# A change to a kernel

A Trainium2 kernel in raw Bass. Each change is traced through the code before it is run; then its result is given, and at the end why.

## The kernel

This version passes the check below. Parts that the changes do not touch are left out, as marked.

~~~python
import concourse.bass as bass
from concourse import mybir
from contextlib import ExitStack
F32 = mybir.dt.float32
BF16 = mybir.dt.bfloat16
FP16 = mybir.dt.float16
I32 = mybir.dt.int32
ALU = mybir.AluOpType
ACT = mybir.ActivationFunctionType
AX = mybir.AxisListType
RMAX = bass.bass_isa.ReduceOp.max
P = 128
F = 512
FC = F // P
H = 8
D = F // H
DE = D + 1
PP, PM = 3, 2
VP, VALW = PP * DE, (PP + PM) * DE
GSCALE = 2.0 ** 4
MSCALE = 2.0 ** 8
SLOPE = 0.2
EPS = 1e-5
BIG = float(2 ** 60)
IB = 1024
KB = IB // P
IB1 = 512
G = 2
LG = 4
RS, RM = 8, 4
BANKS = 8
def build(nc, x, adj, W, a_src, a_dst, W_self, b_self, W_nb, b_nb, W_comb, b_comb, out):
    N = x.shape[0]
    NT = N // P
    NB = N // IB
    NB1 = N // IB1
    NG = NT // G
    NL = NT // LG
    JQ = N // 4
    TQ = JQ // P
    TI = IB1 // P
    CB = TQ * TI * P // 1024
    def dram(name, shape, dt):
        return nc.dram_tensor(name, shape, dt, kind="Internal").ap()
    maskT = dram("maskT_dram", (N, N), BF16)
    diag_raw = dram("diag_dram", (P, NT, P), BF16)
    s_rows = dram("s_rows_dram", (NB, H, IB), F32)
    vals = dram("vals_dram", (H, P, NT, VALW), BF16)
    attn = dram("attn_dram", (NB, H, P, KB * D), F32)
    x1_self = dram("x1_self_dram", (NT, P, 2, F), F32)
    w1_dram = dram("w1_dram", (P, 2 * FC * F + F), F32)
    whole = ExitStack()
    with whole:
        def sem(name):
            return whole.enter_context(nc.semaphore(name))
        def sb(ctx, name, shape, dt):
            return ctx.enter_context(nc.sbuf_tensor(name, shape, dt))
        PS = whole.enter_context(nc.psum_tensor("PS", [P, BANKS, 512], F32))
# ... lines 59 to 62 left out
        d_s = sb(whole, "d_s", [P, NT, 2 * H], F32)
        deg = sb(whole, "deg", [P, NT], F32)
        rdeg = sb(whole, "rdeg", [P, NT], F32)
        a_i = sb(whole, "a_i", [P, H, NT], F32)
        c_i = sb(whole, "c_i", [P, H, NT], F32)
        bias_j = sb(whole, "bias_j", [P, NB, H, NT], F32)
        front = ExitStack()
        XH = sb(front, "XH", [P, NT, F], F32)
        with ExitStack() as ctx:
            Wl = sb(ctx, "Wl", [P, FC, F], F32)
            WT = sb(ctx, "WT", [P, FC, F], F32)
            Wa = sb(ctx, "Wa", [P, FC, 2 * H], F32)
            a_blk = sb(ctx, "a_blk", [P, FC, 2 * H], F32)
            rstd = sb(ctx, "rstd", [P, NT], F32)
# ... lines 77 to 91 left out
            XP = 4
# ... lines 93 to 109 left out
                def _(sp):
                    sp.dma_start(Wl[:], W.rearrange("(c p) f -> p c f", p=P)).then_inc(w_in, 16)
                    n = NT // XP
                    for i in range(XP):
                        sp.dma_start(XH[:, i * n:(i + 1) * n, :],
                                     x[i * n * P:(i + 1) * n * P, :].rearrange("(t p) f -> p t f", p=P)).then_inc(x_in[i], 16)
                    for half in range(2):
                        sp.wait_ge(dg_cast, half)
                        sp.dma_start(dg_in[:], diagonal(adj, half * (NT // 2), NT // 2)).then_inc(dg_ld, 16)
                    with sp.Fori(0, NB1) as b:
                        for q in range(4):
                            sp.wait_ge(mask_ready, b * 4 + q + 1)
                            sp.dma_start(adj_in[:, q % 2],
                                         adj[bass.ds(b * IB1, IB1), q * JQ:(q + 1) * JQ].rearrange("(t p) c -> p t c", p=P)
                                         ).then_inc(adj_ld[q % 2], 16)
                @block.gpsimd
                def _(pool):
                    nc.gpsimd.memset(a_blk[:], 0.0).then_inc(a_cleared, 1)
                    nc.gpsimd.memset(identf[:], 0.0).then_inc(ident_set, 1)
                    nc.gpsimd.memset(identb[:], 0.0).then_inc(ident_set, 1)
                    pool.wait_ge(ident_set, 2)
                    for m in (identf, identb):
                        nc.gpsimd.affine_select(out=m[:], in_=m[:], compare_op=ALU.not_equal, fill=1.0, base=0,
                                                pattern=[[-1, P]], channel_multiplier=1).then_inc(ident_set, 1)
                    pool.wait_ge(dg_copied, 2)
                    pool.dma_start(diag_raw, dg_T[:]).then_inc(dg_out, 16)
                    for i in range(2):
                        pool.wait_ge(stage_out[i], 16 * 2 * NB1 + 16)
                    pool.dma_start(diagonal(maskT, 0, NT), dg_0[:]).then_inc(dg_out, 16)
                    pool.wait_ge(dg_out, 32)
# ... lines 140 to 293 left out
                            for k in range(FC):
                                nc.tensor.matmul(PS[:, B_H, :], h0T[:, q % 2, k, :], WT[:, k, :], start=k == 0, stop=k == FC - 1)
                            for k in range(FC):
                                last = nc.tensor.matmul(PS[:, B_DS, 0:2 * H], h0T[:, q % 2, k, :], Wa[:, k, :],
                                                        start=k == 0, stop=k == FC - 1)
                            last.then_inc(h_ps, 1)
        with ExitStack() as ctx:
            bp = sb(ctx, "bp", [P, H, NT], F32)
            bm = sb(ctx, "bm", [P, H, NT], F32)
            dc = sb(ctx, "dc", [P, H, NT], F32)
            t_i = sb(ctx, "t_i", [P, H, NT], F32)
            lk = sb(ctx, "lk", [P, H, NT], F32)
            dmax = sb(ctx, "dmax", [P, H], F32)
            dall = sb(ctx, "dall", [P, H], F32)
            s_T = sb(ctx, "s_T", [NT, H, P], F32)
            val = sb(ctx, "val", [P, 2, 2, NT, DE], F32)
            parts = sb(ctx, "parts", [P, 2, NT, VALW], BF16)
            Wp = sb(ctx, "Wp", [P, FC, F], F32)
            WpT = sb(ctx, "WpT", [P, FC, F], F32)
            Wc = sb(ctx, "Wc", [P, FC, F], F32)
            fused = sb(ctx, "fused", [P, 2 * FC + 1, F], F32)
            bcol = sb(ctx, "bcol", [P, 2 * FC], F32)
            bwide = sb(ctx, "bwide", [P, 2 * FC, P], F32)
            bc_row = sb(ctx, "bc_row", [P, F], F32)
            dmax_ready, dall_ready, small, exp_done, sT_ps, sT_ready, s_out = (
                sem(n) for n in ("dmax_ready", "dall_ready", "small", "exp_done", "sT_ps", "sT_ready", "s_out"))
            val_ready, hi_ready, rest_ready, mid_ready, minus_ready, plus_ready = (
                sem(n) for n in ("val_ready", "hi_ready", "rest_ready", "mid_ready", "minus_ready", "plus_ready"))
            parts_out = [sem(f"parts_out{i}") for i in range(2)]
            b_in, wide, fused_ps, fused_copied, fused_out = (sem(n) for n in ("b_in", "wide", "fused_ps", "fused_copied", "fused_out"))
            wp_in = [sem(f"wp_in{i}") for i in range(2)]
            wc_in = [sem(f"wc_in{i}") for i in range(2)]
            B_W, B_BIAS = 2, 7
            d_v = d_s[:, :, 0:H].rearrange("p t h -> p h t")
            s_v = d_s[:, :, H:2 * H].rearrange("p t h -> p h t")
            dall_b = dall[:].unsqueeze(2).to_broadcast([P, H, NT])
# ... lines 330 to 332 left out
            with nc.Block() as block:
                @block.sync
                def _(sp):
                    for e in range(2):
                        sp.sem_inc(parts_out[e], 16)
                    sp.dma_start(Wp[:], W_self.rearrange("(c p) f -> p c f", p=P)).then_inc(wp_in[0], 16)
                    sp.dma_start(Wc[:], W_comb[0:F, :].rearrange("(c p) f -> p c f", p=P)).then_inc(wc_in[0], 16)
                    sp.wait_ge(sT_ready, 1)
                    for b in range(NB):
                        sp.dma_start(s_rows[b].rearrange("h (k p) -> k h p", p=P), s_T[b * KB:(b + 1) * KB]).then_inc(s_out, 16)
                    for h in range(H):
                        if h == 1:
                            sp.wait_ge(fused_ps, 1)
                            sp.dma_start(Wp[:], W_nb.rearrange("(c p) f -> p c f", p=P)).then_inc(wp_in[1], 16)
                        if h == 3:
                            sp.wait_ge(fused_ps, 2)
                            sp.dma_start(Wc[:], W_comb[F:2 * F, :].rearrange("(c p) f -> p c f", p=P)).then_inc(wc_in[1], 16)
                        sp.wait_ge(minus_ready, h + 1)
                        sp.wait_ge(plus_ready, h + 3)
                        sp.dma_start(vals[h], parts[:, h % 2]).then_inc(parts_out[h % 2], 16)
                    sp.wait_ge(wide, 2)
                    sp.dma_start(w1_dram, fused[:].rearrange("p k f -> p (k f)")).then_inc(fused_out, 16)
                    for e in range(2):
                        sp.wait_ge(parts_out[e], 16 + 16 * (H // 2))
                    sp.wait_ge(s_out, 16 * NB)
                    sp.wait_ge(fused_out, 16)
                @block.gpsimd
                def _(pool):
                    with nc.allow_non_contiguous_dma(reason="bias columns"):
                        pool.dma_start(bcol[:, 0:FC], b_self.rearrange("(c p) -> p c", p=P)).then_inc(b_in, 16)
                        pool.dma_start(bcol[:, FC:], b_nb.rearrange("(c p) -> p c", p=P)).then_inc(b_in, 16)
                    pool.dma_start(bc_row[:], b_comb.rearrange("(o f) -> o f", o=1).to_broadcast([P, F])).then_inc(b_in, 16)
                    pool.wait_ge(dmax_ready, 1)
                    nc.gpsimd.partition_all_reduce(dall[:], dmax[:], P, RMAX).then_inc(dall_ready, 1)
                    pool.wait_ge(b_in, 48)
                    nc.gpsimd.tensor_copy(bwide[:], bcol[:].unsqueeze(2).to_broadcast([P, 2 * FC, P])).then_inc(wide, 1)
                    pool.sem_inc(plus_ready, 2)
                    with pool.Fori(0, H // 2) as hp:
                        for e in range(2):
                            pool.wait_ge(mid_ready, hp * 2 + e + 1)
                            nc.gpsimd.tensor_tensor(part(e, 2), val[:, e, 0], part(e, 1), ALU.subtract).then_inc(plus_ready, 1)
                @block.tensor
                def _(pe):
                    for h in range(H):
                        last = nc.tensor.transpose(PS[0:NT, h // 4, (h % 4) * P:(h % 4 + 1) * P], d_s[:, :, H + h], identf[:])
                    last.then_inc(sT_ps, 1)
                    for i in range(2):
                        pe.wait_ge(wp_in[i], 16)
                        if i:
                            pe.wait_ge(fused_copied, 2)
                        for k in range(FC):
                            for c in range(FC):
                                last = nc.tensor.transpose(PS[:, B_W + k, c * P:(c + 1) * P], Wp[:, c, k * P:(k + 1) * P], identf[:])
                        last.then_inc(fused_ps, 1)
                        pe.wait_ge(wc_in[i], 16)
                        pe.wait_ge(wide, 1)
                        for c in range(FC):
                            nc.tensor.matmul(PS[:, B_BIAS, :], bwide[:, i * FC + c, :], Wc[:, c, :],
                                             start=i == 0 and c == 0, stop=i == 1 and c == FC - 1)
                        pe.wait_ge(fused_copied, 2 * i + 1)
                        for k in range(FC):
                            for c in range(FC):
                                last = nc.tensor.matmul(PS[:, B_W + k, :], WpT[:, c, k * P:(k + 1) * P], Wc[:, c, :],
                                                        start=c == 0, stop=c == FC - 1)
                        last.then_inc(fused_ps, 1)
# ... lines 398 to 445 left out
                def _(act):
                    def copied(dst, b0, banks, done):
                        act.wait_ge(fused_ps, done)
                        nc.scalar.activation(dst, PS[:, b0:b0 + banks, :], ACT.Copy).then_inc(fused_copied, 1)
                    act.wait_ge(small, 1)
                    nc.scalar.activation(bp[:], dc[:], ACT.Exp).then_inc(exp_done, 1)
                    nc.scalar.activation(bm[:], dc[:], ACT.Exp, scale=SLOPE).then_inc(exp_done, 1)
                    act.wait_ge(small, 5)
                    nc.scalar.activation(a_i[:], a_i[:], ACT.Exp).then_inc(exp_done, 1)
                    nc.scalar.activation(c_i[:], c_i[:], ACT.Exp).then_inc(exp_done, 1)
                    for hp in range(H // 2):
                        def hi(e, s):
                            act.wait_ge(val_ready, hp * 4 + e * 2 + s + 1)
                            nc.scalar.activation(part(e, s * PP), val[:, e, s], ACT.Copy).then_inc(hi_ready, 1)
                        def mid(e):
                            act.wait_ge(rest_ready, hp * 2 + e + 1)
                            nc.scalar.activation(part(e, 1), val[:, e, 0], ACT.Copy).then_inc(mid_ready, 1)
                        act.wait_ge(parts_out[0], (hp + 1) * 16)
                        hi(0, 0)
                        hi(0, 1)
                        mid(0)
                        act.wait_ge(parts_out[1], (hp + 1) * 16)
                        hi(1, 0)
                        hi(1, 1)
                        mid(1)
                        i = hp // 2
                        if hp % 2 == 0:
                            copied(WpT[:], B_W, FC, 2 * i + 1)
                        else:
                            copied(fused[:, i * FC:(i + 1) * FC, :], B_W, FC, 2 * i + 2)
                    copied(fused[:, 2 * FC, :].unsqueeze(1), B_BIAS, 1, 4)
        front.close()
        R = NB * H
        with ExitStack() as ctx:
            mt = sb(ctx, "mt", [P, NT, IB], BF16)
            vt = sb(ctx, "vt", [P, NT, VALW], BF16)
            srow = sb(ctx, "srow", [P, 2, IB], F32)
            stp = sb(ctx, "stp", [P, RS, G, IB], BF16)
            mp = sb(ctx, "mp", [P, RM, G, IB], BF16)
            mm = sb(ctx, "mm", [P, RM, G, IB], BF16)
            acc = sb(ctx, "acc", [P, KB, PP + PM, DE], F32)
            whole_s = sb(ctx, "whole_s", [P, KB, 2, DE], F32)
            joined = sb(ctx, "joined", [P, KB, DE], F32)
            rden = sb(ctx, "rden", [P, KB], F32)
            minus1 = sb(ctx, "minus1", [P, KB], F32)
            o_sb = sb(ctx, "o_sb", [P, KB, D], F32)
            mt_ld = [sem(f"mt_ld{i}") for i in range(2)]
            vt_ld = [sem(f"vt_ld{i}") for i in range(2)]
            srow_ld, srow_used, step_ready, mp_ready, mm_ready, bank_done, acc_ready, acc_free, join, o_out, set_up = (
                sem(n) for n in ("srow_ld", "srow_used", "step_ready", "mp_ready", "mm_ready", "bank_done",
                                 "acc_ready", "acc_free", "join", "o_out", "set_up"))
            ROUND = NG * KB
            JOIN = 7
            bias_f = bias_j[:].rearrange("p b h t -> p (b h t)")
            with nc.Block() as block:
                @block.sync
                def _(sp):
                    def load_srow(b, h):
                        r = b * H + h
                        sp.wait_ge(srow_ld, (r + 1) * 16)
                        sp.wait_ge(srow_used, r + 1)
                        sp.dma_start(srow[:, bass.ds(r % 2, 1)].rearrange("p o i -> p (o i)"),
                                     s_rows[bass.ds(b, 1), bass.ds(h, 1)].rearrange("o q i -> (o q) i").to_broadcast([P, IB])
                                     ).then_inc(srow_ld, 16)
                    def load_groups(b, h, with_mask):
                        r = b * H + h
                        for l in range(NL):
                            js = slice(l * LG, (l + 1) * LG)
                            sp.wait_ge(bank_done, r * ROUND + (l + 1) * (LG // G) * KB)
                            sp.wait_ge(vt_ld[l % 2], (r * (NL // 2) + l // 2 + 1) * 16)
                            sp.dma_start(vt[:, js, :], vals[bass.ds(h, 1), :, js, :].rearrange("o p t c -> (o p) t c")
                                         ).then_inc(vt_ld[l % 2], 16)
                            if with_mask:
                                sp.wait_ge(mt_ld[l % 2], (b * (NL // 2) + l // 2 + 1) * 16)
                                sp.dma_start(mt[:, js, :], maskT[l * LG * P:(l + 1) * LG * P, bass.ds(b * IB, IB)]
                                             .rearrange("(t p) i -> p t i", p=P)).then_inc(mt_ld[l % 2], 16)
                    for ld in (srow_ld, *vt_ld, *mt_ld):
                        sp.sem_inc(ld, 16)
                    with sp.Fori(0, NB) as b:
                        load_srow(b, 0)
                        load_groups(b, 0, True)
                        with sp.Fori(1, H) as h:
                            load_srow(b, h)
                            load_groups(b, h, False)
                @block.scalar
                def _(act):
                    act.sem_inc(srow_used, 2)
                    act.sem_inc(acc_ready, KB)
                    def steps(r, c):
                        for u in range(RS):
                            act.wait_ge(mp_ready, r * NG + c * RS + u + 1)
                            for j in range(G):
                                last = nc.scalar.activation(stp[:, u, j, :], srow[:, bass.ds(r % 2, 1)].rearrange("p o i -> p (o i)"),
                                                            ACT.Relu, bias=bias_f[:, bass.ds(r * NT + c * (RS * G) + u * G + j, 1)])
                            last.then_inc(step_ready, 1)
                    def copy_out(r):
                        act.wait_ge(acc_free, r + 1)
                        for k in range(KB):
                            act.wait_ge(bank_done, (r + 2) * ROUND - KB + k + 1)
                            nc.scalar.activation(acc[:, k].rearrange("p q c -> p (q c)"), PS[:, k, 0:VALW],
                                                 ACT.Copy).then_inc(acc_ready, 1)
                    def store(r):
                        act.wait_ge(join, (r + 1) * JOIN)
                        act.dma_start(attn.rearrange("b h p c -> (b h) p c")[bass.ds(r, 1)].rearrange("o p c -> (o p) c"),
                                      o_sb[:].rearrange("p k c -> p (k c)")).then_inc(o_out, 16)
                    act.sem_inc(o_out, 16)
                    act.wait_ge(srow_ld, 32)
                    steps(0, 0)
                    with act.Fori(1, NG // RS) as c:
                        steps(0, c)
                    with act.Fori(1, R) as r:
                        act.wait_ge(srow_ld, (r + 2) * 16)
                        steps(r, 0)
                        act.wait_ge(step_ready, r * NG)
                        act.sem_inc(srow_used, 1)
                        copy_out(r - 1)
                        with act.Fori(1, NG // RS) as c:
                            steps(r, c)
                        store(r - 1)
                    copy_out(R - 1)
                    store(R - 1)
                    act.wait_ge(o_out, (R + 1) * 16)
                @block.vector
                def _(dve):
                    dve.sem_inc(mp_ready, RS)
                    with dve.Fori(0, NB) as b:
                        with dve.Fori(0, H) as h:
                            with dve.Fori(0, NG // RS) as c:
                                def group(u):
                                    return (b * H + h) * NG + c * RS + u, mt[:, bass.ds(c * (RS * G) + u * G, G), :]
                                def plus(u):
                                    n, m_ = group(u)
                                    l = u * G // LG
                                    dve.wait_ge(step_ready, n + 1)
                                    dve.wait_ge(mt_ld[l % 2], (b * (NL // 2) + c * (RS * G // LG // 2) + l // 2 + 2) * 16)
                                    dve.wait_ge(bank_done, ROUND - (RM - 1) * KB + n * KB)
                                    nc.vector.tensor_tensor(mp[:, u % RM], stp[:, u], m_, ALU.min).then_inc(mp_ready, 1)
                                def minus(u):
                                    n, m_ = group(u)
                                    dve.wait_ge(mp_ready, n + RS + 1)
                                    nc.vector.tensor_tensor(mm[:, u % RM], m_, mp[:, u % RM], ALU.subtract).then_inc(mm_ready, 1)
                                for u in range(0, RS, 2):
                                    plus(u)
                                    plus(u + 1)
                                    minus(u)
                                    minus(u + 1)
# ... lines 592 to 616 left out
                def _(pool):
                    nc.gpsimd.memset(minus1[:], -1.0).then_inc(set_up, 1)
                    pool.wait_ge(set_up, 1)
                    pool.sem_inc(acc_free, 1)
# ... lines 621 to 637 left out
                            pool.wait_ge(o_out, (r + 1) * 16)
                            step(7, nc.gpsimd.tensor_tensor(o_sb[:], joined[:, :, 0:D], rden[:].unsqueeze(2).to_broadcast([P, KB, D]),
                                                            ALU.mult))
        layer1 = ExitStack()
        gh = sb(layer1, "gh", [P, NT, F], FP16)
        gl = sb(layer1, "gl", [P, NT, F], FP16)
        m1a = sb(layer1, "m1a", [P, NT, IB1], BF16)
        m1_ld = [whole.enter_context(nc.semaphore(f"m1_ld{i}")) for i in range(2)]
        m1_dg = [whole.enter_context(nc.semaphore(f"m1_dg{i}")) for i in range(2)]
        def load_mask(sp, m1_, e, b, count):
            sp.dma_start(m1_[:], maskT[:, bass.ds(b * IB1, IB1)].rearrange("(t p) i -> p t i", p=P)).then_inc(m1_ld[e], 16)
            sp.wait_ge(m1_ld[e], count * 16)
            for ti in range(TI):
                sp.dma_start(m1_[:, bass.ds(b * TI + ti, 1), ti * P:(ti + 1) * P],
                             diag_raw[:, bass.ds(b * TI + ti, 1), :]).then_inc(m1_dg[e], 16)
        with ExitStack() as ctx:
            x1 = sb(ctx, "x1", [P, 2, KB, F], F32)
            at = sb(ctx, "at", [P, 2, H, KB, D], F32)
            w1 = sb(ctx, "w1", [P, 2 * FC * F + F], F32)
            wsc = w1[:, 0:FC * F].rearrange("p (k f) -> p k f", k=FC)
            wnc = w1[:, FC * F:2 * FC * F].rearrange("p (k f) -> p k f", k=FC)
            bias_row = w1[:, 2 * FC * F:]
            h1 = sb(ctx, "h1", [P, 2, F], F32)
            h1T = sb(ctx, "h1T", [P, 2, FC, P], F32)
            sf = sb(ctx, "sf", [P, 2, F], F32)
            stats1 = sb(ctx, "stats1", [P, KB, 6], F32)
            mv1 = sb(ctx, "mv1", [P, KB, 2], F32)
            ve1, sd1, tmp1 = (sb(ctx, n, [P, KB], F32) for n in ("ve1", "sd1", "tmp1"))
            gate = sb(ctx, "gate", [P, 1], F32)
            rstd1 = sb(ctx, "rstd1", [P, 2, KB], F32)
            nmr1 = sb(ctx, "nmr1", [P, 2, KB], F32)
            in_ld = [sem(f"in_ld{i}") for i in range(2)]
            w1_ld, x1_ready, st1, sd1_ready, ln_ready, h1_ready, hT_ps, hT_ready, both_ps, self_ready, gh_ready, gl_ready = (
                sem(n) for n in ("w1_ld", "x1_ready", "st1", "sd1_ready", "ln_ready", "h1_ready", "hT_ps", "hT_ready",
                                 "both_ps", "self_ready", "gh_ready", "gl_ready"))
            x1_out = [sem(f"x1_out{i}") for i in range(2)]
            sf_out = [sem(f"sf_out{i}") for i in range(2)]
            LN = 7
            PAIR = 2 * KB
            NPAIR = NB // 2
            with nc.Block() as block:
                @block.sync
                def _(sp):
                    def load(b, e):
                        sp.dma_start(x1[:, e], x[bass.ds(b * IB, IB), :].rearrange("(k p) f -> p k f", p=P)).then_inc(in_ld[e], 16)
                        sp.dma_start(at[:, e].rearrange("p h k d -> p h (k d)"),
                                     attn[bass.ds(b, 1)].rearrange("o h p c -> (o p) h c")).then_inc(in_ld[e], 16)
                    def store(b, bp, e):
                        sp.wait_ge(x1_ready, (b + 1) * KB)
                        sp.dma_start(x1_self[bass.ds(b * KB, KB), :, 0, :].rearrange("k p f -> p k f"), x1[:, e]).then_inc(x1_out[e], 16)
                        for k in range(KB):
                            sp.wait_ge(self_ready, 2 + b * KB + k + 1)
                            sp.dma_start(x1_self[bass.ds(b * KB + k, 1), :, 1, :].rearrange("o p f -> (o p) f"),
                                         sf[:, k % 2]).then_inc(sf_out[k % 2], 16)
                        sp.wait_ge(x1_out[e], (bp + 2) * 16)
                    for e in range(2):
                        sp.sem_inc(x1_out[e], 16)
                        sp.sem_inc(sf_out[e], 16)
                    load(0, 0)
                    sp.dma_start(w1[:], w1_dram).then_inc(w1_ld, 16)
                    load(1, 1)
                    load_mask(sp, m1a, 0, 0, 1)
                    with sp.Fori(0, NPAIR - 1) as bp:
                        for e in range(2):
                            store(bp * 2 + e, bp, e)
                            load(bp * 2 + e + 2, e)
                    for e in range(2):
                        store(NB - 2 + e, NPAIR - 1, e)
                    for e in range(2):
                        sp.wait_ge(sf_out[e], 16 * NT // 2 + 16)
                @block.vector
                def _(dve):
                    def residual(b, bp, e, k):
                        if k == 0:
                            dve.wait_ge(in_ld[e], (bp + 1) * 32)
                        nc.vector.tensor_tensor(x1[:, e, k].rearrange("p (h d) -> p h d", d=D),
                                                x1[:, e, k].rearrange("p (h d) -> p h d", d=D),
                                                at[:, e, :, k, :], ALU.add).then_inc(x1_ready, 1)
                        dve.wait_ge(x1_ready, b * KB + k + 1)
                        nc.vector.bn_stats(stats1[:, k], x1[:, e, k]).then_inc(st1, 1)
                    def coefficients(b, e):
                        dve.wait_ge(st1, b * 2 * KB + KB)
                        nc.vector.memset(gate[:], 0.0)
                        for k in range(KB):
                            nc.vector.bn_aggr(mv1[:, k], stats1[:, k]).then_inc(st1, 1)
                        dve.wait_ge(st1, (b + 1) * 2 * KB)
                        def ln(n, ins):
                            ins.then_inc(ln_ready, 1)
                            dve.wait_ge(ln_ready, b * LN + n)
                        ln(1, nc.vector.tensor_scalar(ve1[:], mv1[:, :, 1], EPS, None, ALU.add))
                        dve.wait_ge(sd1_ready, b + 1)
                        ln(2, nc.vector.reciprocal(rstd1[:, e], sd1[:]))
                        ln(3, nc.vector.tensor_tensor(tmp1[:], rstd1[:, e], rstd1[:, e], ALU.mult))
# ... lines 731 to 735 left out
                    def products_out(b, k):
                        t = b * KB + k
                        dve.wait_ge(both_ps, t + 3)
                        dve.wait_ge(sf_out[k % 2], (b * (KB // 2) + k // 2 + 1) * 16)
                        nc.vector.tensor_tensor(sf[:, k % 2], PS[:, 2 + k % 2, :], bias_row, ALU.add).then_inc(self_ready, 1)
                        dve.wait_ge(gh_ready, t + 1)
                        nc.vector.scalar_tensor_tensor(out=gl[:, bass.ds(t, 1)].rearrange("p o f -> p (o f)"), in0=PS[:, 4 + k % 2, :],
                                                       scalar=GSCALE, in1=gh[:, bass.ds(t, 1)].rearrange("p o f -> p (o f)"),
                                                       op0=ALU.mult, op1=ALU.subtract).then_inc(gl_ready, 1)
                    def tiles(b, bp, e, ahead):
                        for k in range(KB):
                            if ahead and k < KB // 2:
                                residual(b + 1, bp + e, 1 - e, 2 * k)
                                residual(b + 1, bp + e, 1 - e, 2 * k + 1)
                            if ahead and k == KB // 2:
                                coefficients(b + 1, 1 - e)
                            products_out(b, k)
                    dve.sem_inc(self_ready, 2)
                    dve.sem_inc(gl_ready, 2)
                    for k in range(KB):
                        residual(0, 0, 0, k)
                    coefficients(0, 0)
                    dve.wait_ge(w1_ld, 16)
                    with dve.Fori(0, NPAIR - 1) as bp:
                        tiles(bp * 2, bp, 0, True)
                        tiles(bp * 2 + 1, bp, 1, True)
                    tiles(NB - 2, NPAIR - 1, 0, True)
                    tiles(NB - 1, NPAIR - 1, 1, False)
                @block.scalar
                def _(act):
                    def root(b):
                        act.wait_ge(ln_ready, b * LN + 1)
                        nc.scalar.activation(sd1[:], ve1[:], ACT.Sqrt).then_inc(sd1_ready, 1)
                    def normalise(t, p):
                        e, k = p // KB, p % KB
                        act.wait_ge(hT_ps, t + 1)
                        nc.scalar.activation(h1[:, k % 2], x1[:, e, k], ACT.Relu, bias=nmr1[:, e, k:k + 1],
                                             scale=rstd1[:, e, k:k + 1]).then_inc(h1_ready, 1)
                    def transposed(t, p):
                        act.wait_ge(hT_ps, t + 3)
                        act.wait_ge(both_ps, t + 1)
                        nc.scalar.activation(h1T[:, p % 2], PS[:, p % 2, :].rearrange("p (k c) -> p k c", k=FC), ACT.Copy).then_inc(hT_ready, 1)
                    def high(t, p):
                        act.wait_ge(both_ps, t + 3)
                        nc.scalar.activation(gh[:, bass.ds(t, 1)].rearrange("p o f -> p (o f)"), PS[:, 4 + p % 2, :], ACT.Copy,
                                             scale=GSCALE).then_inc(gh_ready, 1)
                    def tiles(bp, last):
                        t0 = bp * PAIR
                        for p in range(PAIR):
                            if p == KB // 2 + 1:
                                root(bp * 2 + 1)
                                act.wait_ge(ln_ready, (bp * 2 + 2) * LN)
                            if p == KB + KB // 2 + 1 and not last:
                                root(bp * 2 + 2)
                                act.wait_ge(ln_ready, (bp * 2 + 3) * LN)
                            if p > 0:
                                high(t0 + p - 1, p - 1)
                            if p < PAIR - 1 or not last:
                                transposed(t0 + p + 1, p + 1)
                            if p < PAIR - 2 or not last:
                                normalise(t0 + p + 2, (p + 2) % PAIR)
                        high(t0 + PAIR - 1, PAIR - 1)
                    root(0)
                    act.wait_ge(ln_ready, LN)
                    act.sem_inc(hT_ready, 2)
                    normalise(0, 0)
# ... lines 802 to 807 left out
                def _(pe):
                    def transposes(t, k):
                        pe.wait_ge(h1_ready, t + 1)
                        pe.wait_ge(hT_ready, t + 1)
                        for c in range(FC):
                            last = nc.tensor.transpose(PS[:, k % 2, c * P:(c + 1) * P], h1[:, k % 2, c * P:(c + 1) * P], identf[:])
                        last.then_inc(hT_ps, 1)
                    def products(t, k):
                        pe.wait_ge(hT_ready, t + 3)
                        pe.wait_ge(self_ready, t + 1)
                        pe.wait_ge(gl_ready, t + 1)
                        for w_, bank in ((wsc, 2), (wnc, 4)):
                            for c in range(FC):
                                last = nc.tensor.matmul(PS[:, bank + k % 2, :], h1T[:, k % 2, c, :], w_[:, c, :], start=c == 0, stop=c == FC - 1)
                        last.then_inc(both_ps, 1)
                    pe.sem_inc(hT_ps, 2)
                    pe.sem_inc(both_ps, 2)
                    pe.wait_ge(w1_ld, 16)
                    transposes(0, 0)
                    with pe.Fori(0, NB - 1) as b:
                        for k in range(KB):
                            transposes(b * KB + k + 1, k + 1)
                            products(b * KB + k, k)
                    for k in range(KB):
                        t = (NB - 1) * KB + k
                        if k < KB - 1:
                            transposes(t + 1, k + 1)
                        products(t, k)
        with ExitStack() as ctx:
            m1b = sb(ctx, "m1b", [P, NT, IB1], BF16)
            xs = sb(ctx, "xs", [P, 4, 2, F], F32)
            y = sb(ctx, "y", [P, F], F32)
            fin = sb(ctx, "fin", [P, 2, F], F32)
            xs_ld = [sem(f"xs_ld{i}") for i in range(TI)]
            fin_out = [sem(f"fin_out{i}") for i in range(2)]
            sum_ps, y_ready, fin_ready = (sem(n) for n in ("sum_ps", "y_ready", "fin_ready"))
            JL = 4
            with nc.Block() as block:
                @block.sync
                def _(sp):
                    load_mask(sp, m1b, 1, 1, 1)
                    with sp.Fori(0, NB1 // 2 - 1) as bp:
                        for e, m1_ in enumerate((m1a, m1b)):
                            sp.wait_ge(sum_ps, (bp * 2 + e + 1) * TI)
                            load_mask(sp, m1_, e, bp * 2 + 2 + e, bp + 2)
                @block.gpsimd
                def _(pool):
                    with pool.Fori(0, NB1) as b:
                        for ti in range(TI):
                            pool.wait_ge(fin_ready, b * TI + ti + 1)
                            pool.dma_start(xs[:, ti].rearrange("p s f -> p (s f)"),
                                           x1_self[bass.ds(b * TI + ti, 1)].rearrange("o p s f -> (o p) (s f)")).then_inc(xs_ld[ti], 16)
                @block.tensor
                def _(pe):
                    with pe.Fori(0, NB1 // 2) as bp:
                        for e, m1_ in enumerate((m1a, m1b)):
                            pe.wait_ge(m1_dg[e], (bp + 1) * 16 * TI)
                            for ti in range(TI):
                                pe.wait_ge(y_ready, (bp * 2 + e) * TI + ti + 1)
                                def tiles(j0, first, last_):
                                    for j in range(JL):
                                        for g_ in (gh, gl):
                                            ins = nc.tensor.matmul(
                                                PS[:, ti, :], m1_[:, bass.ds(j0 + j, 1), ti * P:(ti + 1) * P].rearrange("p o c -> p (o c)"),
                                                g_[:, bass.ds(j0 + j, 1), :].rearrange("p o c -> p (o c)"),
                                                start=first and j == 0 and g_ is gh, stop=last_ and j == JL - 1 and g_ is gl)
                                    return ins
                                tiles(0, True, False)
                                with pe.Fori(JL, NT - JL, JL) as j0:
                                    tiles(j0, False, False)
                                tiles(NT - JL, False, True).then_inc(sum_ps, 1)
                @block.vector
                def _(dve):
                    dve.sem_inc(fin_ready, TI)
                    dve.sem_inc(y_ready, TI)
                    with dve.Fori(0, NB1) as b:
                        for ti in range(TI):
                            t = b * TI + ti
                            dve.wait_ge(xs_ld[ti], (b + 1) * 16)
                            dve.wait_ge(fin_ready, t + TI)
                            dve.wait_ge(sum_ps, t + 1)
                            nc.vector.scalar_tensor_tensor(out=y[:], in0=PS[:, ti, :], scalar=rdeg[:, bass.ds(t, 1)],
                                                           in1=xs[:, ti, 1, :], op0=ALU.mult, op1=ALU.add).then_inc(y_ready, 1)
                            dve.wait_ge(y_ready, t + TI + 1)
                            dve.wait_ge(fin_out[ti % 2], (b * (TI // 2) + ti // 2 + 1) * 16)
                            nc.vector.scalar_tensor_tensor(out=fin[:, ti % 2], in0=y[:], scalar=0.0, in1=xs[:, ti, 0, :],
                                                           op0=ALU.max, op1=ALU.add).then_inc(fin_ready, 1)
                @block.scalar
                def _(act):
                    for e in range(2):
                        act.sem_inc(fin_out[e], 16)
                    with act.Fori(0, NB1) as b:
                        for ti in range(TI):
                            t = b * TI + ti
                            act.wait_ge(fin_ready, t + TI + 1)
                            act.dma_start(out[bass.ds(t * P, P), :], fin[:, ti % 2]).then_inc(fin_out[ti % 2], 16)
                    for e in range(2):
                        act.wait_ge(fin_out[e], NT // 2 * 16 + 16)
        layer1.close()
_INS = ["x", "adj", "L0_gnn_W", "L0_gnn_a_src", "L0_gnn_a_dst", "L1_gnn_W_self", "L1_gnn_b_self",
        "L1_gnn_W_nb", "L1_gnn_b_nb", "L1_gnn_W_comb", "L1_gnn_b_comb"]
def kernel(**inputs):
# ... lines 910 to 915 left out
    for name in _INS:
        a = _np.ascontiguousarray(inputs[name])
        arrays[f"in_{name}_dram"] = a
        args.append(nc.dram_tensor(f"in_{name}_dram", a.shape, _mybir.dt.from_np(a.dtype), kind="ExternalInput").ap())
    out = nc.dram_tensor("out_0_dram", inputs["x"].shape, _mybir.dt.float32, kind="ExternalOutput").ap()
# ... lines 921 to 924 left out
~~~

## The check

Each version is built for the chip and then run in the instruction-level simulator with its race detector on. The run must end, and the outputs must be finite and agree with the reference within bounds. A version can fail by a data race, a semaphore race, a deadlock, NaN or inf, wrong values, a read of memory that it has not written, or a refusal by the build. The simulator fills memory that was never written with NaN and refuses most reads of bytes that still belong to an earlier tile.

## Change 1, to the kernel above

~~~diff
--- before.py
+++ after.py
@@ -48,7 +48,6 @@
     vals = dram("vals_dram", (H, P, NT, VALW), BF16)
     attn = dram("attn_dram", (NB, H, P, KB * D), F32)
     x1_self = dram("x1_self_dram", (NT, P, 2, F), F32)
-    w1_dram = dram("w1_dram", (P, 2 * FC * F + F), F32)
     whole = ExitStack()
     with whole:
         def sem(name):
@@ -66,8 +65,11 @@
         a_i = sb(whole, "a_i", [P, H, NT], F32)
         c_i = sb(whole, "c_i", [P, H, NT], F32)
         bias_j = sb(whole, "bias_j", [P, NB, H, NT], F32)
-        front = ExitStack()
-        XH = sb(front, "XH", [P, NT, F], F32)
+        region = sb(whole, "region", [P, NT * F], F32)
+        XH = region[:].rearrange("p (t f) -> p t f", t=NT)
+        mt = region[:].bitcast(BF16).rearrange("p (t i) -> p t i", t=NT)
+        x1 = region[:, 0:2 * KB * F].rearrange("p (e k f) -> p e k f", e=2, k=KB)
+        m1a = region[:, 2 * KB * F:].bitcast(BF16).rearrange("p (t i) -> p t i", t=NT)
         with ExitStack() as ctx:
             Wl = sb(ctx, "Wl", [P, FC, F], F32)
             WT = sb(ctx, "WT", [P, FC, F], F32)
@@ -297,6 +299,7 @@
                                 last = nc.tensor.matmul(PS[:, B_DS, 0:2 * H], h0T[:, q % 2, k, :], Wa[:, k, :],
                                                         start=k == 0, stop=k == FC - 1)
                             last.then_inc(h_ps, 1)
+        fused = sb(whole, "fused", [P, 2 * FC + 1, F], F32)
         with ExitStack() as ctx:
             bp = sb(ctx, "bp", [P, H, NT], F32)
             bm = sb(ctx, "bm", [P, H, NT], F32)
@@ -307,20 +310,20 @@
             dall = sb(ctx, "dall", [P, H], F32)
             s_T = sb(ctx, "s_T", [NT, H, P], F32)
             val = sb(ctx, "val", [P, 2, 2, NT, DE], F32)
-            parts = sb(ctx, "parts", [P, 2, NT, VALW], BF16)
             Wp = sb(ctx, "Wp", [P, FC, F], F32)
             WpT = sb(ctx, "WpT", [P, FC, F], F32)
             Wc = sb(ctx, "Wc", [P, FC, F], F32)
-            fused = sb(ctx, "fused", [P, 2 * FC + 1, F], F32)
             bcol = sb(ctx, "bcol", [P, 2 * FC], F32)
             bwide = sb(ctx, "bwide", [P, 2 * FC, P], F32)
             bc_row = sb(ctx, "bc_row", [P, F], F32)
+            sb(ctx, "clear", [P, 256], F32)
+            parts = sb(ctx, "parts", [P, 2, NT, VALW], BF16)
             dmax_ready, dall_ready, small, exp_done, sT_ps, sT_ready, s_out = (
                 sem(n) for n in ("dmax_ready", "dall_ready", "small", "exp_done", "sT_ps", "sT_ready", "s_out"))
             val_ready, hi_ready, rest_ready, mid_ready, minus_ready, plus_ready = (
                 sem(n) for n in ("val_ready", "hi_ready", "rest_ready", "mid_ready", "minus_ready", "plus_ready"))
             parts_out = [sem(f"parts_out{i}") for i in range(2)]
-            b_in, wide, fused_ps, fused_copied, fused_out = (sem(n) for n in ("b_in", "wide", "fused_ps", "fused_copied", "fused_out"))
+            b_in, wide, fused_ps, fused_copied = (sem(n) for n in ("b_in", "wide", "fused_ps", "fused_copied"))
             wp_in = [sem(f"wp_in{i}") for i in range(2)]
             wc_in = [sem(f"wc_in{i}") for i in range(2)]
             B_W, B_BIAS = 2, 7
@@ -340,7 +343,7 @@
                     sp.wait_ge(sT_ready, 1)
                     for b in range(NB):
                         sp.dma_start(s_rows[b].rearrange("h (k p) -> k h p", p=P), s_T[b * KB:(b + 1) * KB]).then_inc(s_out, 16)
-                    for h in range(H):
+                    for h in range(H - 1):
                         if h == 1:
                             sp.wait_ge(fused_ps, 1)
                             sp.dma_start(Wp[:], W_nb.rearrange("(c p) f -> p c f", p=P)).then_inc(wp_in[1], 16)
@@ -350,12 +353,9 @@
                         sp.wait_ge(minus_ready, h + 1)
                         sp.wait_ge(plus_ready, h + 3)
                         sp.dma_start(vals[h], parts[:, h % 2]).then_inc(parts_out[h % 2], 16)
-                    sp.wait_ge(wide, 2)
-                    sp.dma_start(w1_dram, fused[:].rearrange("p k f -> p (k f)")).then_inc(fused_out, 16)
-                    for e in range(2):
-                        sp.wait_ge(parts_out[e], 16 + 16 * (H // 2))
+                    sp.wait_ge(parts_out[0], 16 + 16 * (H // 2))
+                    sp.wait_ge(parts_out[1], 16 * (H // 2))
                     sp.wait_ge(s_out, 16 * NB)
-                    sp.wait_ge(fused_out, 16)
                 @block.gpsimd
                 def _(pool):
                     with nc.allow_non_contiguous_dma(reason="bias columns"):
@@ -474,10 +474,20 @@
                         else:
                             copied(fused[:, i * FC:(i + 1) * FC, :], B_W, FC, 2 * i + 2)
                     copied(fused[:, 2 * FC, :].unsqueeze(1), B_BIAS, 1, 4)
-        front.close()
+        m1_ld = [whole.enter_context(nc.semaphore(f"m1_ld{i}")) for i in range(2)]
+        m1_dg = [whole.enter_context(nc.semaphore(f"m1_dg{i}")) for i in range(2)]
+        def load_mask(sp, m1_, e, b, count):
+            sp.dma_start(m1_[:], maskT[:, bass.ds(b * IB1, IB1)].rearrange("(t p) i -> p t i", p=P)).then_inc(m1_ld[e], 16)
+            sp.wait_ge(m1_ld[e], count * 16)
+            for ti in range(TI):
+                sp.dma_start(m1_[:, bass.ds(b * TI + ti, 1), ti * P:(ti + 1) * P],
+                             diag_raw[:, bass.ds(b * TI + ti, 1), :]).then_inc(m1_dg[e], 16)
+        x_ld = [whole.enter_context(nc.semaphore(f"x_ld{i}")) for i in range(2)]
+        def load_x(sp, b, e):
+            sp.dma_start(x1[:, e], x[bass.ds(b * IB, IB), :].rearrange("(k p) f -> p k f", p=P)).then_inc(x_ld[e], 16)
         R = NB * H
         with ExitStack() as ctx:
-            mt = sb(ctx, "mt", [P, NT, IB], BF16)
+            minus1 = sb(ctx, "minus1", [P, KB], F32)
             vt = sb(ctx, "vt", [P, NT, VALW], BF16)
             srow = sb(ctx, "srow", [P, 2, IB], F32)
             stp = sb(ctx, "stp", [P, RS, G, IB], BF16)
@@ -487,7 +497,6 @@
             whole_s = sb(ctx, "whole_s", [P, KB, 2, DE], F32)
             joined = sb(ctx, "joined", [P, KB, DE], F32)
             rden = sb(ctx, "rden", [P, KB], F32)
-            minus1 = sb(ctx, "minus1", [P, KB], F32)
             o_sb = sb(ctx, "o_sb", [P, KB, D], F32)
             mt_ld = [sem(f"mt_ld{i}") for i in range(2)]
             vt_ld = [sem(f"vt_ld{i}") for i in range(2)]
@@ -524,9 +533,14 @@
                     with sp.Fori(0, NB) as b:
                         load_srow(b, 0)
                         load_groups(b, 0, True)
+                        sp.wait_ge(parts_out[1], 16 + 16 * (H // 2))
                         with sp.Fori(1, H) as h:
                             load_srow(b, h)
                             load_groups(b, h, False)
+                    sp.wait_ge(mm_ready, R * NG)
+                    for e in range(2):
+                        load_x(sp, e, e)
+                    load_mask(sp, m1a, 0, 0, 1)
                 @block.scalar
                 def _(act):
                     act.sem_inc(srow_used, 2)
@@ -551,8 +565,10 @@
                     act.sem_inc(o_out, 16)
                     act.wait_ge(srow_ld, 32)
                     steps(0, 0)
+                    act.dma_start(vals[H - 1], parts[:, 1]).then_inc(parts_out[1], 16)
                     with act.Fori(1, NG // RS) as c:
                         steps(0, c)
+                    act.wait_ge(parts_out[1], 16 + 16 * (H // 2))
                     with act.Fori(1, R) as r:
                         act.wait_ge(srow_ld, (r + 2) * 16)
                         steps(r, 0)
@@ -641,22 +657,9 @@
         layer1 = ExitStack()
         gh = sb(layer1, "gh", [P, NT, F], FP16)
         gl = sb(layer1, "gl", [P, NT, F], FP16)
-        m1a = sb(layer1, "m1a", [P, NT, IB1], BF16)
-        m1_ld = [whole.enter_context(nc.semaphore(f"m1_ld{i}")) for i in range(2)]
-        m1_dg = [whole.enter_context(nc.semaphore(f"m1_dg{i}")) for i in range(2)]
-        def load_mask(sp, m1_, e, b, count):
-            sp.dma_start(m1_[:], maskT[:, bass.ds(b * IB1, IB1)].rearrange("(t p) i -> p t i", p=P)).then_inc(m1_ld[e], 16)
-            sp.wait_ge(m1_ld[e], count * 16)
-            for ti in range(TI):
-                sp.dma_start(m1_[:, bass.ds(b * TI + ti, 1), ti * P:(ti + 1) * P],
-                             diag_raw[:, bass.ds(b * TI + ti, 1), :]).then_inc(m1_dg[e], 16)
         with ExitStack() as ctx:
-            x1 = sb(ctx, "x1", [P, 2, KB, F], F32)
             at = sb(ctx, "at", [P, 2, H, KB, D], F32)
-            w1 = sb(ctx, "w1", [P, 2 * FC * F + F], F32)
-            wsc = w1[:, 0:FC * F].rearrange("p (k f) -> p k f", k=FC)
-            wnc = w1[:, FC * F:2 * FC * F].rearrange("p (k f) -> p k f", k=FC)
-            bias_row = w1[:, 2 * FC * F:]
+            wsc, wnc, bias_row = fused[:, 0:FC, :], fused[:, FC:2 * FC, :], fused[:, 2 * FC, :]
             h1 = sb(ctx, "h1", [P, 2, F], F32)
             h1T = sb(ctx, "h1T", [P, 2, FC, P], F32)
             sf = sb(ctx, "sf", [P, 2, F], F32)
@@ -666,9 +669,9 @@
             gate = sb(ctx, "gate", [P, 1], F32)
             rstd1 = sb(ctx, "rstd1", [P, 2, KB], F32)
             nmr1 = sb(ctx, "nmr1", [P, 2, KB], F32)
-            in_ld = [sem(f"in_ld{i}") for i in range(2)]
-            w1_ld, x1_ready, st1, sd1_ready, ln_ready, h1_ready, hT_ps, hT_ready, both_ps, self_ready, gh_ready, gl_ready = (
-                sem(n) for n in ("w1_ld", "x1_ready", "st1", "sd1_ready", "ln_ready", "h1_ready", "hT_ps", "hT_ready",
+            at_ld = [sem(f"at_ld{i}") for i in range(2)]
+            x1_ready, st1, sd1_ready, ln_ready, h1_ready, hT_ps, hT_ready, both_ps, self_ready, gh_ready, gl_ready = (
+                sem(n) for n in ("x1_ready", "st1", "sd1_ready", "ln_ready", "h1_ready", "hT_ps", "hT_ready",
                                  "both_ps", "self_ready", "gh_ready", "gl_ready"))
             x1_out = [sem(f"x1_out{i}") for i in range(2)]
             sf_out = [sem(f"sf_out{i}") for i in range(2)]
@@ -678,10 +681,9 @@
             with nc.Block() as block:
                 @block.sync
                 def _(sp):
-                    def load(b, e):
-                        sp.dma_start(x1[:, e], x[bass.ds(b * IB, IB), :].rearrange("(k p) f -> p k f", p=P)).then_inc(in_ld[e], 16)
+                    def load_attention(b, e):
                         sp.dma_start(at[:, e].rearrange("p h k d -> p h (k d)"),
-                                     attn[bass.ds(b, 1)].rearrange("o h p c -> (o p) h c")).then_inc(in_ld[e], 16)
+                                     attn[bass.ds(b, 1)].rearrange("o h p c -> (o p) h c")).then_inc(at_ld[e], 16)
                     def store(b, bp, e):
                         sp.wait_ge(x1_ready, (b + 1) * KB)
                         sp.dma_start(x1_self[bass.ds(b * KB, KB), :, 0, :].rearrange("k p f -> p k f"), x1[:, e]).then_inc(x1_out[e], 16)
@@ -693,14 +695,13 @@
                     for e in range(2):
                         sp.sem_inc(x1_out[e], 16)
                         sp.sem_inc(sf_out[e], 16)
-                    load(0, 0)
-                    sp.dma_start(w1[:], w1_dram).then_inc(w1_ld, 16)
-                    load(1, 1)
-                    load_mask(sp, m1a, 0, 0, 1)
+                    load_attention(0, 0)
+                    load_attention(1, 1)
                     with sp.Fori(0, NPAIR - 1) as bp:
                         for e in range(2):
                             store(bp * 2 + e, bp, e)
-                            load(bp * 2 + e + 2, e)
+                            load_x(sp, bp * 2 + e + 2, e)
+                            load_attention(bp * 2 + e + 2, e)
                     for e in range(2):
                         store(NB - 2 + e, NPAIR - 1, e)
                     for e in range(2):
@@ -709,7 +710,8 @@
                 def _(dve):
                     def residual(b, bp, e, k):
                         if k == 0:
-                            dve.wait_ge(in_ld[e], (bp + 1) * 32)
+                            dve.wait_ge(x_ld[e], (bp + 1) * 16)
+                            dve.wait_ge(at_ld[e], (bp + 1) * 16)
                         nc.vector.tensor_tensor(x1[:, e, k].rearrange("p (h d) -> p h d", d=D),
                                                 x1[:, e, k].rearrange("p (h d) -> p h d", d=D),
                                                 at[:, e, :, k, :], ALU.add).then_inc(x1_ready, 1)
@@ -755,7 +757,6 @@
                     for k in range(KB):
                         residual(0, 0, 0, k)
                     coefficients(0, 0)
-                    dve.wait_ge(w1_ld, 16)
                     with dve.Fori(0, NPAIR - 1) as bp:
                         tiles(bp * 2, bp, 0, True)
                         tiles(bp * 2 + 1, bp, 1, True)
@@ -822,7 +823,6 @@
                         last.then_inc(both_ps, 1)
                     pe.sem_inc(hT_ps, 2)
                     pe.sem_inc(both_ps, 2)
-                    pe.wait_ge(w1_ld, 16)
                     transposes(0, 0)
                     with pe.Fori(0, NB - 1) as b:
                         for k in range(KB):
@@ -836,7 +836,6 @@
         with ExitStack() as ctx:
             m1b = sb(ctx, "m1b", [P, NT, IB1], BF16)
             xs = sb(ctx, "xs", [P, 4, 2, F], F32)
-            y = sb(ctx, "y", [P, F], F32)
             fin = sb(ctx, "fin", [P, 2, F], F32)
             xs_ld = [sem(f"xs_ld{i}") for i in range(TI)]
             fin_out = [sem(f"fin_out{i}") for i in range(2)]
@@ -884,13 +883,12 @@
                         for ti in range(TI):
                             t = b * TI + ti
                             dve.wait_ge(xs_ld[ti], (b + 1) * 16)
-                            dve.wait_ge(fin_ready, t + TI)
+                            dve.wait_ge(fin_out[ti % 2], (b * (TI // 2) + ti // 2 + 1) * 16)
                             dve.wait_ge(sum_ps, t + 1)
-                            nc.vector.scalar_tensor_tensor(out=y[:], in0=PS[:, ti, :], scalar=rdeg[:, bass.ds(t, 1)],
+                            nc.vector.scalar_tensor_tensor(out=fin[:, ti % 2], in0=PS[:, ti, :], scalar=rdeg[:, bass.ds(t, 1)],
                                                            in1=xs[:, ti, 1, :], op0=ALU.mult, op1=ALU.add).then_inc(y_ready, 1)
                             dve.wait_ge(y_ready, t + TI + 1)
-                            dve.wait_ge(fin_out[ti % 2], (b * (TI // 2) + ti // 2 + 1) * 16)
-                            nc.vector.scalar_tensor_tensor(out=fin[:, ti % 2], in0=y[:], scalar=0.0, in1=xs[:, ti, 0, :],
+                            nc.vector.scalar_tensor_tensor(out=fin[:, ti % 2], in0=fin[:, ti % 2], scalar=0.0, in1=xs[:, ti, 0, :],
                                                            op0=ALU.max, op1=ALU.add).then_inc(fin_ready, 1)
                 @block.scalar
                 def _(act):
~~~

### Trace

**Step 1. The diff in order.**
- The `w1_dram` tensor is removed.
- `XH` becomes a view of a kernel-long `region`. `mt`, `x1` and `m1a` become views of the same bytes.
- `fused` moves to `whole`, allocated after the first context closes.
- `parts` moves last in its context behind a 256-word `clear`; `fused_out` goes.
- The sync loop stores `H - 1` heads. The `minus_ready`/`plus_ready` waits for head 7 and the `wide` wait go with the rest.
- `m1_ld`, `m1_dg`, `load_mask` move up; `x_ld`, `load_x` are new.
- `minus1` moves first; `mt` leaves the attention context.
- Sync in the attention block gains a `parts_out[1]` wait, an `mm_ready` wait, and `x1`/`m1a` loads. Scalar gains the store of `vals[H - 1]` and a wait.
- Layer 1 reads `fused`; `in_ld` splits into `x_ld` and `at_ld`; `w1_ld` goes.
- The last block drops `y` and works in place in `fin`.

**Step 2. View shapes.** N is not printed; 4096 is the size at which the printed buffers nearly fill SBUF, so NT=32, NB=4, NG=16, R=32. `region` is 16384 words. `mt` needs 32·1024 bf16 = 16384 words. `x1` takes words 0 to 8191 (2·8·512). `m1a` takes 8192 words = 16384 bf16 = 32·512. All fit, and each view steps one row in dim 0.

**Step 3. Does `mt` overwrite a live `XH`?** `mt` is first written by sync in the attention block, after the value block has ended. The value block can read `XH` (`value` is left out), and its instructions end at the block's end. The kernel needs that join anyway: `gh`'s and `gl`'s last tiles are read in the final block with no wait on `gh_ready` or `gl_ready`. Closed by the block boundary.

**Step 4. Do `x1` and `m1a` overwrite a live `mt`?** Sync does `sp.wait_ge(mm_ready, R * NG)`, value 512. Vector adds one per `minus`, 32·16 = 512, and the last `minus` reads `m_` after waiting for its `mp_ready`. So every printed read of `mt` is finished. Each `mt` load landed before Vector used it: at b=3, c=1, l//2=1 the wait is (12+2+1+2)·16 = 17·16, and the total is 1+16 increments of 16. Tensor's lines are left out; the printed masks it needs are `mp` and `mm`. Closed by the 512 wait.

**Step 5. Where does `parts[:, 1]` lie once its context is closed?** Offsets from the end of `fused`, value context: five 1024-byte tensors 5120, `dmax` and `dall` to 5184, `s_T` to 9280, `val` (33280) to 42560, three weights to 67136, `bcol` 67168, `bwide` 71264, `bc_row` 73312, `clear` 74336. `parts[:, 0]` is 74336–95136 and `parts[:, 1]` is 95136–115936.

Attention context: `minus1` to 32, `vt` (20800) to 20832, `srow` 29024, `stp` 61792, `mp` 78176, `mm` 94560, `acc` 104960, `whole_s` 109120, `joined` 111200, `rden` 111232, `o_sb` 113280. `mm` ends 576 bytes below `parts[:, 1]`. Early writers `stp`, `mp`, `mm`, `vt`, `srow` and `minus1` miss it. `acc` through `o_sb` overlap it.

**Step 6. Are the overlapping writes ordered after the late store?** Scalar issues `act.dma_start(vals[H - 1], parts[:, 1])`, then `act.wait_ge(parts_out[1], 16 + 16 * (H // 2))`, 80, before the r loop. The count is 16 + three stores (h=1,3,5) = 64, plus this one = 80, so all 16 engine increments are needed. The first `copy_out(0)` into `acc` follows. Gpsimd's combining steps are partly left out; they consume `acc`, whose data appears only after `copy_out`, and `o_sb` follows `joined`. The initial `acc_ready` of KB carries no `acc` data. Printed lines order them.

**Step 7. `parts[:, 0]` under `mp` and `mm`.** The sync wait is `parts_out[0] >= 80`: 16 + four stores. For index 1 it waits 64. Both are reachable and exact.

**Step 8. Is `parts[:, 1]` complete when Scalar stores it?** Its writers are Scalar, Vector and Gpsimd in the previous block. The removed waits for head 7 are replaced by the block's join from step 3.

**Step 9. Who reads `vals[7]`?** Sync's Fori over h starts after `sp.wait_ge(parts_out[1], 80)`, and head 0 reads only `vals[0]`. Can it deadlock? Scalar needs `srow_ld` 32 and `mp_ready` 1..8 for `steps(0, 0)`. `mp_ready` starts at 8 and `load_srow(b, 0)` precedes the new wait, so the store is issued. Sync is free for `load_groups(0, 0)` too. No cycle.

**Step 10. `fused` in place of `w1`.** The weights are slices 0..3 and 4..7, with the bias row at 8, matching the flat layout removed. Scalar writes all three; the later bias work is in left-out lines, inside the same block. Nothing in the attention block shares its bytes. Tensor and Vector read it after two block ends, so no `w1_ld` is needed.

**Step 11. Split load counts.** The `x_ld[e]` first increment comes from the attention block, and `at_ld[e]` from the layer-1 block. `residual(b+1, bp+e, 1-e, …)` waits (bp+e+1)·16. For bp=0, e=0, buffer 1 waits 16; for e=1, buffer 0 waits 32, its second load, issued after `store(0)`. The last case (b=3, buffer 1) waits 32, also the total. `store` waits `x1_out` before `load_x`, and its `self_ready` waits put the reads of `x1` behind it. `at` is read before `x1_ready`. In-flight `m1_dg` copies are held by the last block's wait of 64.

**Step 12. In-place `fin`.** At t=0 the wait is 16, the initial value. At t=2 it is 32, so the store of t=0 has read `fin[:, 0]`. At b=7, ti=3 it is (14+1+1)·16 = 256: 16 plus 15 stores, the fifteenth being t=29. That store waited on `fin_ready`, so the second operation of t-2 is finished as well. `y_ready >= t + TI + 1` covers the read-after-write. The dropped `fin_ready` wait protected only `y`. Equal input and output patterns make the overlap harmless.

**Step 13. Space, in bytes.** Persistent: 65536+18432+2048+128+128+1024+1024+4096 = 92416; identities 768 give 93184. Last context: +65536 (`gh`, `gl`) +32768 +16384 +4096 = 211968, against 212992 (208 KiB by the Trainium skill's page on SBUF, which says ≈). That leaves about 1 KiB at most. Value context: 93184+115936 = 209120. Attention: 93184+113280 = 206464. Layer 1 stays near 204300. Four lines after `PS` are left out; the identities must be among them, and anything else there above 1 KiB would break the last sum. The printed lines give a fit.

**Step 14. Weighing.** No fault follows from the printed lines. The riskiest access is the store from the released `parts[:, 1]`, closed by the 576-byte gap and by Scalar's wait for 80 before `copy_out`. The remaining doubt is the margin of about 1 KiB at most. The forecast is a pass.

Verdict before the run: it passes the check (chance of passing: 83 in 100).

### Result

The version passed the check.

## Why change 1 passed

A near version failed with a data race:

~~~text
RaceCondition: Single-core race (core 0)
READ(parts) without proper synchronization with prior op WRITE(minus1) which is Pool instruction #31, but this READ is only synchronized with Pool instructions through #30. The current op is SDMA packets on HWDGE queue of Activation (qActDynamicHW) engines 0,1,2,3,4,5,6,7,8,9,10,11,12,13,14,15 (#48 on engine 0).
Prior Instruction I-2857 :  PL Memset out=[dt.float32@minus1_set:[[8, 128], [1, 8]]] mode=Const constant=3212836864  update:S[set_up]++1
[cut]
~~~

From that version to this one:

~~~diff
--- before.py
+++ after.py
@@ -488,4 +488,5 @@
         R = NB * H
         with ExitStack() as ctx:
+            minus1 = sb(ctx, "minus1", [P, KB], F32)
             vt = sb(ctx, "vt", [P, NT, VALW], BF16)
             srow = sb(ctx, "srow", [P, 2, IB], F32)
@@ -497,5 +498,4 @@
             joined = sb(ctx, "joined", [P, KB, DE], F32)
             rden = sb(ctx, "rden", [P, KB], F32)
-            minus1 = sb(ctx, "minus1", [P, KB], F32)
             o_sb = sb(ctx, "o_sb", [P, KB, D], F32)
             mt_ld = [sem(f"mt_ld{i}") for i in range(2)]
~~~

`parts` is released after the value block, yet Scalar still issues `act.dma_start(vals[H - 1], parts[:, 1])` in the attention block. Every attention buffer on those bytes must therefore be written only after that copy ends.

With N=4096 (not printed), `parts[:, 1]` occupies bytes 95136–115936 from the end of `fused`. In the near version `minus1` stood after `rden`, at 111200–111232, inside it. Pool's first instruction, `nc.gpsimd.memset(minus1[:], -1.0)`, waits for nothing, and Scalar waits for no Pool semaphore before the copy. The message names exactly this pair: the WRITE of `minus1`, Pool #31, and the READ of `parts`, ordered only after Pool #30. The constant 3212836864 is -1.0.

Here `minus1` comes first, at 0–32. The buffers written early, `vt` to `mm`, end at 94560, 576 bytes below `parts[:, 1]`; the 1024-byte `clear` provides that gap. `acc` to `o_sb` still overlap it. Scalar's `act.wait_ge(parts_out[1], 16 + 16 * (H // 2))`, 80, comes before `copy_out(0)` and so orders `acc`.

The rule comes from the code and the message: a released buffer with a copy still to run needs each new writer of its bytes to be ordered with that copy. Nothing orders the memset, so only its address protects it.

On a chip. No chip run of this version is shown, and a pass in the simulator leaves that open.

The trace in hindsight. The forecast was right. Step 5 decided it: it listed `minus1` among the early writers and placed it at 0–32, clear of `parts[:, 1]`. Step 6 carried the rest.

Step 6 is false in "Printed lines order them": they order `acc` only. The Gpsimd waits before `whole_s`, `joined` and `rden` are left out, and the printed `o_out` wait for r=0 is 16, which `act.sem_inc(o_out, 16)` already gives.

Step 2 guessed N. Step 13 placed the identities in left-out lines, and its margin depends on them; the pass settles that the version fits. The pass also settles, for the simulator, the left-out Gpsimd ordering.

To carry over. When a copy out of a released buffer, issued by Sync or Scalar, is moved into the next block, lay the new buffers over the copy's byte range and find for each writer there, setup memsets included, the wait that follows the copy; a compute writer with no such wait must lie outside the range.
